# A change to a kernel

A Trainium2 kernel in raw Bass. Each change is traced through the code before it is run; then its result is given, and at the end why.

## The inputs

From the reference program:

~~~python
kernel_name = 'mk_flamingo_gated_d1_seqx_r4_c4e83a'
~~~

The reference program's inputs, by name, type and shape:

~~~text
x: float32 [8, 512, 256]
ctx_1024: float32 [8, 512, 256]
g_xattn: float32 [1]
g_ffn: float32 [1]
L0_xattn_Wq: float32 [256, 256]
L0_xattn_Wk: float32 [256, 256]
L0_xattn_Wv: float32 [256, 256]
L0_xattn_Wo: float32 [256, 256]
L0_ffn_Wg: float32 [256, 8]
L0_ffn_bg: float32 [8]
L0_ffn_W1: float32 [8, 256, 256]
L0_ffn_b1: float32 [8, 256]
L0_ffn_W2: float32 [8, 256, 256]
L0_ffn_b2: float32 [8, 256]
~~~

## The kernel

This version passes the check below. Parts that the changes do not touch are left out, as marked.

~~~python
from contextlib import ExitStack
import concourse.bass as bass
from concourse import mybir
ALU = mybir.AluOpType
ACT = mybir.ActivationFunctionType
AX = mybir.AxisListType
F32 = mybir.dt.float32
BF16 = mybir.dt.bfloat16
I32 = mybir.dt.int32
U32 = mybir.dt.uint32
P = 128
D = 256
KC = D // P
H = 16
EPS = 1e-5
GB = 4
T8 = 8
T_DVE = 4
E = 8
RING = 8
ROW = D + 4
C_ID, C_TRI, C_MASK, C_REV, C_BASE, C_TRI8 = 0, P, 2 * P, 2 * P + 8, 2 * P + 16, 2 * P + 24
C_TOK = C_TRI8 + 64
C_NUM = C_TOK + 32
C_BLK = C_NUM + 32
def wait(eng, sem, value):
    if isinstance(value, int) and value <= 0:
        return
    eng.wait_ge(sem, value)
def wait_apart(eng, sem, value, passed):
    if isinstance(value, int) and value <= 0:
        return
    eng.wait_ge(sem, value)
    eng.sem_inc(passed, 1)
class Steps:
    def __init__(self, eng, sem, call, per_call):
        self.eng, self.sem, self.base, self.per, self.at = eng, sem, call * per_call, per_call, 0
    def then(self, ins, passed=None):
        ins.then_inc(self.sem, 1)
        self.at += 1
        assert self.at <= self.per
        if passed is None:
            self.eng.wait_ge(self.sem, self.base + self.at)
        else:
            wait_apart(self.eng, self.sem, self.base + self.at, passed)
def flamingo_block(nc, x, ctx_t, g_x, g_f, w_qkvo, wg, bg, w1b, w2, b2, consts, out):
    tokens = x.shape[0]
    tiles = tokens // P
    pairs = tiles // 2
    region = tokens + P
    blocks = tiles + E
    x_v = x.rearrange("(p j) d -> p j d", p=P)
    rows = nc.dram_tensor("routed_rows", (E * region + P, ROW), F32).ap()
    with ExitStack() as stack:
        def sb(name, shape, dt=F32):
            return stack.enter_context(nc.sbuf_tensor("sb_" + name, shape, dt))
        def ps(name, shape):
            return stack.enter_context(nc.psum_tensor("ps_" + name, shape, F32))
        def sem(name):
            return stack.enter_context(nc.semaphore(name))
        cst = sb("cst", [P, C_BLK + blocks])
        wt = sb("wt", [P, 4, KC, D])
        wg_sb = sb("wg", [P, KC, E])
        bg_sb = sb("bg", [P, E])
        w2_sb = sb("w2", [P, E, KC, D])
        b2_sb = sb("b2", [P, E, D])
        gates = sb("gates", [P, 2])
        tg = sb("tg", [P, 2])
        tri = sb("tri", [P, P], BF16)
        ones = sb("ones", [P, P], BF16)
        neg_half = sb("neg_half", [P, 2])
        x_sb = sb("x", [P, tiles, D])
        ct = sb("ct", [P, KC, 2, P])
        st = sb("st", [P, 2, 6])
        mv = sb("mv", [P, 2, 2])
# ... lines 76 to 95 left out
        ot = sb("ot", [P, KC, 2, P])
        xs = sb("xs", [P, 2, ROW])
        st1 = sb("st1", [P, 2, 6])
        ve1 = sb("ve1", [P, 2])
        x1n = sb("x1n", [P, 2, D])
        x1t = sb("x1t", [P, KC, 2, P])
        lg = sb("lg", [P, 2, E])
        lm = sb("lm", [P, 2])
        le = sb("le", [P, 2, E])
        lw = sb("lw", [P, 2])
        oh = sb("oh", [P, 2, E])
        oh_b = sb("oh_b", [P, 2, E], BF16)
        base = sb("base", [P, E])
        rb = sb("rb", [P, 2, E])
        tot = sb("tot", [P, 2, E])
        pos = sb("pos", [P, 2])
        pos_i = sb("pos_i", [P, 2], U32)
        pad_row = sb("pad_row", [P, ROW])
        pad_i = sb("pad_i", [P, E], I32)
        cnt = sb("cnt", [P, E])
        nbm = sb("nbm", [P, E, 32])
        nb = sb("nb", [P, E])
        cmm = sb("cmm", [P, E, E])
        cum = sb("cum", [P, 2, E])
        org = sb("org", [P, E])
        bm = sb("bm", [P, 3, blocks, E])
        br = sb("br", [P, 4, blocks])
        tab = sb("tab", [P, 2, blocks], I32)
        w1_sb = [sb(f"w1_{i}", [P, KC * D + KC]) for i in range(RING)]
        xb = [sb(f"xb_{i}", [P, ROW]) for i in range(RING)]
        xbn = [sb(f"xbn_{i}", [P, D]) for i in range(2)]
        xbt = [sb(f"xbt_{i}", [P, KC, P]) for i in range(2)]
        ht = [sb(f"ht_{i}", [P, KC, P]) for i in range(2)]
        yo = [sb(f"yo_{i}", [P, D]) for i in range(2)]
        yf = [sb(f"yf_{i}", [P, D]) for i in range(2)]
        tok_i = [sb(f"tok_i_{i}", [P, 1], U32) for i in range(2)]
        tr = [ps(f"tr{i}", [P, 512]) for i in range(2)]
        pr = [ps(f"pr{i}", [P, 512]) for i in range(2)]
        s_ps = ps("s", [P, 1024])
        o_ps = ps("o", [P, 1024])
        cst_in, wt_in, gate_in, late_in = sem("cst_in"), sem("wt_in"), sem("gate_in"), sem("late_in")
        x_in, ct_in = sem("x_in"), sem("ct_in")
# ... lines 138 to 145 left out
        qt_out, kt_out, vt_out = sem("qt_out"), sem("kt_out"), sem("vt_out")
        kb_done, vb_done = sem("kb_done"), sem("vb_done")
        score_done = sem("score_done")
        max_done, sub_done, exp_done = sem("max_done"), sem("sub_done"), sem("exp_done")
        at_done, at_out = sem("at_done"), sem("at_out")
        sum_done, inv_done, rt_done = sem("sum_done"), sem("inv_done"), sem("rt_done")
        av_done = sem("av_done")
        om_done = sem("om_done")
        cn_done, ot_done, ot_out, wo_done = sem("cn_done"), sem("ot_done"), sem("ot_out"), sem("wo_done")
        res_step, res_var, res_pow, res_done = sem("res_step"), sem("res_var"), sem("res_pow"), sem("res_done")
        x1t_done, x1t_out, lg_done = sem("x1t_done"), sem("x1t_out"), sem("lg_done")
        pick_step, oh_done, rank_done = sem("pick_step"), sem("oh_done"), sem("rank_done")
        pos_step, rank_read, pos_done = sem("pos_step"), sem("rank_read"), sem("pos_done")
        routed = sem("routed")
        pad_done, pad_in = sem("pad_done"), sem("pad_in")
        tab_step, tab_done = sem("tab_step"), sem("tab_done")
        xb_in = [sem(f"xb_in{i}") for i in range(RING)]
        w1_in = [sem(f"w1_in{i}") for i in range(RING)]
        xbn_done, xbt_done, xbt_out = sem("xbn_done"), sem("xbt_done"), sem("xbt_out")
        h_done, gelu_done = sem("h_done"), sem("gelu_done")
        y_done, yb_done, yf_done = sem("y_done"), sem("yb_done"), sem("yf_done")
        stored = [sem(f"stored{i}") for i in range(2)]
        ident = cst[:, C_ID:C_ID + P]
        block = stack.enter_context(nc.Block())
        def slots(eng, pre, slot):
            pre()
            slot(0)
            slot(1)
            with eng.Fori(2, pairs - 1) as k:
                slot(k)
            slot(pairs - 1)
            slot(pairs)
            slot(pairs + 1)
        def has(k, shift):
            return not isinstance(k, int) or 0 <= k + shift < pairs
        def block_slots(eng, slot, skew):
            for b in range(RING):
                slot(b, b, 0)
            with eng.Fori(1, blocks // RING - 1) as turn:
                for q in range(RING):
                    slot(RING * turn + q, q, turn)
            for b in range(blocks - RING, blocks + skew):
                slot(b, b % RING, b // RING)
        @block.sync
        def _(sp):
            def pre():
                sp.dma_start(cst[:], consts).then_inc(cst_in, 16)
                sp.dma_start(x_sb[:, 0:2, :], x_v[:, 0:2, :]).then_inc(x_in, 16)
                sp.dma_start(ct[:].rearrange("p a b c -> p (a b c)"), ctx_t[0]).then_inc(ct_in, 16)
                sp.dma_start(wt[:], w_qkvo).then_inc(wt_in, 16)
                sp.dma_start(gates[:, 0:1], g_x.partition_broadcast(P)).then_inc(gate_in, 16)
                sp.dma_start(gates[:, 1:2], g_f.partition_broadcast(P)).then_inc(gate_in, 16)
                sp.dma_start(wg_sb[:], wg).then_inc(gate_in, 16)
                sp.dma_start(bg_sb[:], bg.partition_broadcast(P)).then_inc(gate_in, 16)
            def load(n):
                sp.wait_ge(x_in, 16 * n)
                sp.dma_start(x_sb[:, bass.ds(2 * n, 2), :], x_v[:, bass.ds(2 * n, 2), :]).then_inc(x_in, 16)
                sp.wait_ge(v_done, n)
                sp.dma_start(ct[:].rearrange("p a b c -> p (a b c)"),
                             ctx_t[bass.ds(n, 1)].rearrange("a p f -> p (a f)")).then_inc(ct_in, 16)
            pre()
            load(1)
            sp.wait_ge(consts_ok, 1)
            sp.dma_start(rows[E * region:E * region + P, :], pad_row[:]).then_inc(pad_in, 16)
            sp.dma_start(w2_sb[:], w2).then_inc(late_in, 16)
            sp.dma_start(b2_sb[:].rearrange("p e d -> p (e d)"), b2.partition_broadcast(P)).then_inc(late_in, 16)
            with sp.Fori(2, pairs) as n:
                load(n)
            sp.wait_ge(pad_done, 1)
            for e in range(E):
                row = sp.value_load(pad_i[0:1, e:e + 1], min_val=0, max_val=E * region)
                sp.dma_start(rows[bass.ds(row, P), :], pad_row[:]).then_inc(pad_in, 16)
            sp.wait_ge(tab_done, 1)
            sp.wait_ge(routed, 32 * pairs)
            sp.wait_ge(pad_in, 16 * (E + 1))
            def fetch(b, q, turn):
                row = sp.value_load(tab[0:1, 0, bass.ds(b, 1)], min_val=0, max_val=E * region)
                ex = sp.value_load(tab[0:1, 1, bass.ds(b, 1)], min_val=0, max_val=E - 1)
                wait(sp, yf_done, b - RING + 1)
                sp.dma_start(xb[q][:], rows[bass.ds(row, P), :]).then_inc(xb_in[q], 16)
                wait(sp, gelu_done, b - RING + 1)
                sp.dma_start(w1_sb[q][:], w1b[bass.ds(ex, 1)].rearrange("a p f -> p (a f)")).then_inc(w1_in[q], 16)
            block_slots(sp, fetch, 0)
            for i in range(2):
                sp.wait_ge(stored[i], 8 * blocks)
        @block.tensor
        def _(pe):
            def transpose_x(n):
                pe.wait_ge(ln_done, n + 1)
                wait(pe, qt_out, n)
                for kc in range(KC):
                    for s in range(2):
                        q = (kc * 2 + s) * P
                        last = pe.transpose(tr[0][:, q:q + P], xn[:, s, kc * P:(kc + 1) * P], ident)
                last.then_inc(xt_done, 1)
            def project(src, w, bank, done):
                for s in range(2):
                    for kc in range(KC):
                        last = pe.matmul(pr[bank][:, s * D:(s + 1) * D], lhsT=src[:, kc, s, :],
                                         rhs=wt[:, w, kc, :], start=(kc == 0), stop=(kc == KC - 1))
                last.then_inc(done, 1)
            def project_k(n):
                pe.wait_ge(ct_in, 16 * (n + 1))
                wait(pe, yq_out, n)
                wait(pe, oh_done, n - 2)
                project(ct, 1, 1, k_done)
            def project_v(n):
                wait(pe, yv_out, n)
                wait(pe, rank_read, n - 2)
                project(ct, 2, 0, v_done)
            def project_q(n):
                pe.wait_ge(xt_out, n + 1)
                pe.wait_ge(yk_out, n + 1)
                project(xt, 0, 1, q_done)
            def transpose_y(y, bank, done):
                for g in range(GB):
                    last = pe.transpose(tr[bank][:, g * P:(g + 1) * P],
                                        y[:, T8 * g:T8 * (g + 1), :].rearrange("p t h -> p (t h)"), ident)
                last.then_inc(done, 1)
            def transpose_k(n):
                pe.wait_ge(yk_out, n + 1)
                pe.wait_ge(xt_out, n + 1)
                transpose_y(y_k, 0, kt_done)
            def transpose_v(n):
                pe.wait_ge(yv_out, n + 1)
                wait(pe, vt_out, n)
                wait(pe, ot_out, n - 1)
                transpose_y(y_v, 1, vt_done)
            def transpose_q(n):
                pe.wait_ge(yq_out, n + 1)
                pe.wait_ge(kt_out, n + 1)
                wait(pe, at_out, 2 * n - 1)
                transpose_y(y_q, 0, qt_done)
            def scores(n):
                pe.wait_ge(qt_out, n + 1)
                pe.wait_ge(kb_done, 2 * n + 2)
                wait(pe, sub_done, 2 * n)
                if isinstance(n, int) and n == 0:
                    pe.wait_ge(zero_ok, 1)
                for s in range(2):
                    for g in range(GB):
                        for c in range(4):
                            i = (g * 4 + c) * 2 + s
                            q = s * 512 + g * P
                            last = pe.matmul(s_ps[32 * c:32 * c + H, q:q + P], lhsT=qt[:, i, :],
                                             rhs=kb[:, i, :, :].rearrange("p t j -> p (t j)"),
                                             start=True, stop=True)
                    last.then_inc(score_done, 1)
            def transpose_a(n, more):
# ... lines 295 to 304 left out
            def values(n):
                pe.wait_ge(vb_done, n + 1)
                wait(pe, om_done, 2 * n)
                for s in range(2):
                    pe.wait_ge(at_out, 2 * n + s + 1)
                    for g in range(GB):
                        for c in range(4):
                            i = (g * 4 + c) * 2 + s
                            q = s * 512 + g * P
                            last = pe.matmul(o_ps[32 * c:32 * c + H, q:q + P], lhsT=at[:, s, g, c, :],
                                             rhs=vb[:, i, :, :].rearrange("p t h -> p (t h)"),
                                             start=True, stop=True)
                    last.then_inc(av_done, 1)
            def transpose_o(n):
# ... lines 319 to 350 left out
            def ranks(n):
                pe.wait_ge(oh_done, n + 1)
                rhs = oh_b[:].rearrange("p s e -> p (s e)")
                pe.matmul(pr[0][:, 0:2 * E], lhsT=tri[:], rhs=rhs, start=True, stop=True)
                pe.matmul(pr[0][:, 2 * E:4 * E], lhsT=ones[:], rhs=rhs, start=True, stop=True).then_inc(rank_done, 1)
            def slot(k):
                more = has(k, 1)
                if has(k, 0):
                    scores(k)
                if has(k, -2):
                    ranks(k - 2)
                if more:
                    transpose_x(k + 1)
                    project_k(k + 1)
                if has(k, -1):
                    transpose_o(k - 1)
                if more:
                    project_v(k + 1)
                    transpose_k(k + 1)
                    project_q(k + 1)
                    transpose_v(k + 1)
                if has(k, -1):
                    project_o(k - 1, more)
                if has(k, 0):
                    transpose_a(k, more)
                if more:
                    transpose_q(k + 1)
                if has(k, 0):
                    values(k)
                if has(k, -1):
                    transpose_x1(k - 1, 2 * k + 2 if has(k, 0) else 2 * pairs)
                    logits(k - 1, more)
            def pre():
                pe.wait_ge(cst_in, 16)
                transpose_x(0)
                pe.wait_ge(wt_in, 16)
                project_k(0)
                project_v(0)
                transpose_k(0)
                project_q(0)
                transpose_v(0)
                transpose_q(0)
                pe.wait_ge(gate_in, 64)
                pe.wait_ge(consts_ok, 1)
            slots(pe, pre, slot)
            def transpose_b(b, i):
                pe.wait_ge(xbn_done, b + 1)
                wait(pe, xbt_out, b - 1)
                for kc in range(KC):
                    last = pe.transpose(tr[i][:, kc * P:(kc + 1) * P], xbn[i][:, kc * P:(kc + 1) * P], ident)
                last.then_inc(xbt_done, 1)
            def layer1(b, q, turn):
                i = q % 2
                pe.wait_ge(xbt_out, b + 1)
                pe.wait_ge(w1_in[q], 16 * (turn + 1))
                wait(pe, gelu_done, b - 1)
                for ic in range(KC):
                    for kc in range(KC):
                        last = pe.matmul(pr[i][:, ic * P:(ic + 1) * P],
                                         lhsT=w1_sb[q][:, kc * D + ic * P:kc * D + (ic + 1) * P],
                                         rhs=xbt[i][:, kc, :], start=(kc == 0), stop=(kc == KC - 1))
                last.then_inc(h_done, 1)
            def layer2(b, i):
                ex = pe.value_load(tab[0:1, 1, bass.ds(b, 1)], min_val=0, max_val=E - 1)
                pe.wait_ge(gelu_done, b + 1)
                wait(pe, yb_done, b - 1)
                for ic in range(KC):
                    last = pe.matmul(o_ps[:, 512 * i:512 * i + D], lhsT=ht[i][:, ic, :],
                                     rhs=w2_sb[:, bass.ds(ex, 1), ic, :].rearrange("p a d -> p (a d)"),
                                     start=(ic == 0), stop=(ic == KC - 1))
                last.then_inc(y_done, 1)
            pe.wait_ge(late_in, 32)
            pe.wait_ge(tab_done, 1)
            transpose_b(0, 0)
            transpose_b(1, 1)
            def expert_slot(b, q, turn):
                i = q % 2
                known = isinstance(b, int)
                if not known or b < blocks:
                    layer1(b, q, turn)
                if not known or b > 0:
                    layer2(b - 1, 1 - i)
                if not known or b + 2 < blocks:
                    transpose_b(b + 2, i)
            block_slots(pe, expert_slot, 1)
        @block.scalar
        def _(act):
            def copy_xt(n):
                act.wait_ge(xt_done, n + 1)
                wait(act, q_done, n)
                act.copy(xt[:].rearrange("p a b c -> p (a b c)"), tr[0][:]).then_inc(xt_out, 1)
            def copy_qt(n):
                act.wait_ge(qt_done, n + 1)
                wait(act, score_done, 2 * n)
                act.copy(qt[:].rearrange("p a b -> p (a b)"), tr[0][:]).then_inc(qt_out, 1)
            def copy_kt(n):
                act.wait_ge(kt_done, n + 1)
                wait(act, kb_done, 2 * n)
                act.copy(kt[:].rearrange("p a b -> p (a b)"), tr[0][:]).then_inc(kt_out, 1)
            def copy_vt(n):
                act.wait_ge(vt_done, n + 1)
                wait(act, vb_done, n)
                act.copy(vt[:].rearrange("p a b -> p (a b)"), tr[1][:]).then_inc(vt_out, 1)
            def spread(dst, src, first):
                for t in range(first, T8):
                    last = act.activation(dst[:, :, t, :], src[:], ACT.Copy, scale=cst[:, C_MASK + t:C_MASK + t + 1])
                return last
            def spread_k(n):
                wait(act, score_done, 2 * n)
                act.wait_ge(kt_out, n + 1)
                spread(kb, kt, T_DVE).then_inc(kb_done, 1)
            def spread_v(n):
                wait(act, av_done, 2 * n)
                act.wait_ge(vt_out, n + 1)
                spread(vb, vt, 0).then_inc(vb_done, 1)
            def exps(n, s):
                act.wait_ge(sub_done, 2 * n + s + 1)
                act.activation(pe_x[:, s, :], pe_x[:, s, :], ACT.Exp, scale=float(H) ** -0.5).then_inc(exp_done, 1)
            def copy_at(n, s):
                act.wait_ge(at_done, 2 * n + s + 1)
                wait(act, av_done, 2 * n)
                act.copy(at[:, s].rearrange("p g c i -> p (g c) i"),
                         tr[s][:].rearrange("p (q w) -> p q w", w=32)[:, :, 0:H]).then_inc(at_out, 1)
            def copy_ot(n):
                act.wait_ge(ot_done, n + 1)
                wait(act, wo_done, n)
                act.copy(ot[:].rearrange("p a b c -> p (a b c)"), tr[1][:]).then_inc(ot_out, 1)
            def copy_x1t(n):
                act.wait_ge(x1t_done, n + 1)
                wait(act, lg_done, n)
                act.copy(x1t[:].rearrange("p a b c -> p (a b c)"), tr[1][:]).then_inc(x1t_out, 1)
            def slot(k):
                more = has(k, 1)
                if has(k, 0):
                    spread_v(k)
                if more:
                    copy_xt(k + 1)
                if has(k, 0):
                    exps(k, 0)
                if has(k, -1):
                    copy_ot(k - 1)
                if has(k, 0):
                    exps(k, 1)
                if more:
                    copy_kt(k + 1)
                    spread_k(k + 1)
                    copy_vt(k + 1)
                if has(k, 0):
                    copy_at(k, 0)
                    copy_at(k, 1)
                if more:
                    copy_qt(k + 1)
                if has(k, -1):
                    copy_x1t(k - 1)
            def pre():
                act.wait_ge(gate_in, 64)
                act.activation(tg[:], gates[:], ACT.Tanh).then_inc(tanh_ok, 1)
                copy_xt(0)
                copy_kt(0)
                spread_k(0)
                copy_vt(0)
                copy_qt(0)
            slots(act, pre, slot)
            def expert_slot(b, q, turn):
                i = q % 2
                known = isinstance(b, int)
                if not known or b < blocks:
                    act.wait_ge(h_done, b + 1)
                    wait(act, y_done, b - 1)
                    for ic in range(KC):
                        last = act.activation(ht[i][:, ic, :], pr[i][:, ic * P:(ic + 1) * P], ACT.Gelu,
                                              bias=w1_sb[q][:, KC * D + ic:KC * D + ic + 1])
                    last.then_inc(gelu_done, 1)
                if not known or b + 2 < blocks:
                    copy_xbt(b + 2, i)
            def copy_xbt(b, i):
                act.wait_ge(xbt_done, b + 1)
                wait(act, h_done, b - 1)
                act.copy(xbt[i][:].rearrange("p a b -> p (a b)"), tr[i][:, 0:KC * P]).then_inc(xbt_out, 1)
            copy_xbt(0, 0)
            copy_xbt(1, 1)
            block_slots(act, expert_slot, 0)
        @block.vector
        def _(dve):
            def stats_x(n):
                step = Steps(dve, ln_step, n, 2)
                dve.wait_ge(x_in, 16 * (n + 1))
                for s in range(2):
                    last = dve.bn_stats(st[:, s, :], x_sb[:, bass.ds(2 * n + s, 1), :].rearrange("p a d -> p (a d)"))
                step.then(last, passed_dve)
                for s in range(2):
                    last = dve.bn_aggr(mv[:, s, :], st[:, s, :])
                step.then(last)
                dve.tensor_scalar(ve[:], mv[:, :, 1], EPS, None, ALU.add).then_inc(ln_var, 1)
            def norm_x(n):
                dve.wait_ge(ln_pow, n + 1)
                wait(dve, xt_done, n)
                for s in range(2):
                    last = dve.tensor_scalar(xn[:, s, :], x_sb[:, bass.ds(2 * n + s, 1), :].rearrange("p a d -> p (a d)"),
                                             mv[:, s, 0:1], rstd[:, s:s + 1], ALU.subtract, ALU.mult)
                last.then_inc(ln_done, 1)
            def turn_qk(n, done, done_t, y, bank, out_sem):
                dve.wait_ge(done, n + 1)
                wait(dve, done_t, n)
                dve.transpose(y[:].rearrange("p t h -> p h t"),
                              pr[bank][:].rearrange("p (s h i) -> p h s i", s=2, h=H)).then_inc(out_sem, 1)
# ... lines 557 to 561 left out
            def spread_k(n):
                dve.wait_ge(kt_out, n + 1)
                wait(dve, score_done, 2 * n)
                for t in range(T_DVE):
                    last = dve.tensor_scalar(kb[:, :, t, :], kt[:], cst[:, C_MASK + t:C_MASK + t + 1], None, ALU.mult)
                last.then_inc(kb_done, 1)
            def shift(n, s):
                dve.wait_ge(score_done, 2 * n + s + 1)
                sv = s_ps[:, 512 * s:512 * (s + 1)].rearrange("p (t j) -> p t j", j=H)
                dve.tensor_reduce(mx[:, s, :], sv, AX.X, ALU.max).then_inc(max_done, 1)
                wait(dve, at_done, 2 * n)
                dve.wait_ge(max_done, 2 * n + s + 1)
                dve.tensor_tensor(pe_x[:, s, :].rearrange("p (t j) -> p t j", j=H), sv,
                                  mx[:, s, :].unsqueeze(2).broadcast_to([P, 32, H]), ALU.subtract).then_inc(sub_done, 1)
            def sums(n, s):
                dve.wait_ge(exp_done, 2 * n + s + 1)
                dve.tensor_reduce(sm[:, s, :], pe_x[:, s, :].rearrange("p (t j) -> p t j", j=H), AX.X, ALU.add).then_inc(sum_done, 1)
            def invert(n):
                dve.wait_ge(sum_done, 2 * n + 2)
# ... lines 581 to 589 left out
            def residual(n):
                step = Steps(dve, res_step, n, 3)
                dve.wait_ge(wo_done, n + 1)
                wait(dve, routed, 32 * n)
                step.then(dve.scalar_tensor_tensor(xs[:, :, 0:D], pr[0][:].rearrange("p (s d) -> p s d", s=2), tg[:, 0:1],
                                                   x_sb[:, bass.ds(2 * n, 2), :], ALU.mult, ALU.add))
                for s in range(2):
                    last = dve.bn_stats(st1[:, s, :], xs[:, s, 0:D])
# ... lines 598 to 600 left out
                step.then(last)
                dve.tensor_scalar(ve1[:], xs[:, :, D + 1], EPS, None, ALU.add).then_inc(res_var, 1)
                dve.tensor_copy(xs[:, :, D + 2], cst[:, bass.ds(C_TOK + 2 * n, 2)])
            def norm_x1(n):
                dve.wait_ge(res_pow, n + 1)
                wait(dve, x1t_done, n)
                for s in range(2):
                    last = dve.tensor_scalar(x1n[:, s, :], xs[:, s, 0:D], xs[:, s, D:D + 1], xs[:, s, D + 1:D + 2],
                                             ALU.subtract, ALU.mult)
                last.then_inc(res_done, 1)
            def wide(ap):
                return ap.unsqueeze(1).broadcast_to([P, 2, E])
            def deep(ap):
                return ap.unsqueeze(2).broadcast_to([P, 2, E])
            def pick(n):
                step = Steps(dve, pick_step, n, 5)
                dve.wait_ge(lg_done, n + 1)
                step.then(dve.tensor_tensor(lg[:], pr[1][:, 0:2 * E].rearrange("p (s e) -> p s e", s=2), wide(bg_sb[:]), ALU.add))
                step.then(dve.tensor_reduce(lm[:], lg[:], AX.X, ALU.max))
                step.then(dve.tensor_tensor(lg[:], lg[:], deep(lm[:]), ALU.is_equal))
                step.then(dve.tensor_tensor(le[:], lg[:], wide(cst[:, C_REV:C_REV + E]), ALU.mult))
                step.then(dve.tensor_reduce(lw[:], le[:], AX.X, ALU.max))
                wait(dve, rank_done, n)
                dve.tensor_tensor(oh[:], le[:], deep(lw[:]), ALU.is_equal)
                dve.tensor_tensor(oh_b[:], le[:], deep(lw[:]), ALU.is_equal).then_inc(oh_done, 1)
            def place(n):
                step = Steps(dve, pos_step, n, 6)
                dve.wait_ge(rank_done, n + 1)
                dve.tensor_copy(tot[:].rearrange("p s e -> p (s e)"), pr[0][:, 2 * E:4 * E])
                step.then(dve.tensor_tensor(rb[:], pr[0][:, 0:2 * E].rearrange("p (s e) -> p s e", s=2), wide(base[:]), ALU.add))
                dve.sem_inc(rank_read, 1)
                step.then(dve.tensor_tensor(rb[:, 1, :], rb[:, 1, :], tot[:, 0, :], ALU.add))
                step.then(dve.tensor_tensor(rb[:], rb[:], oh[:], ALU.mult))
                step.then(dve.tensor_reduce(pos[:], rb[:], AX.X, ALU.add))
                dve.tensor_copy(pos_i[:], pos[:]).then_inc(pos_done, 1)
                step.then(dve.tensor_tensor(base[:], base[:], tot[:, 0, :], ALU.add))
                step.then(dve.tensor_tensor(base[:], base[:], tot[:, 1, :], ALU.add))
            def slot(k):
                more = has(k, 1)
                if has(k, 2):
                    stats_x(k + 2)
                if has(k, 0):
                    shift(k, 0)
                    shift(k, 1)
                if has(k, -2):
                    place(k - 2)
                if more:
                    turn_qk(k + 1, k_done, kt_done, y_k, 1, yk_out)
                if has(k, 2):
                    norm_x(k + 2)
                if has(k, 0):
                    sums(k, 0)
                if more:
                    turn_v(k + 1)
                if has(k, 0):
                    sums(k, 1)
                    invert(k)
                if more:
                    turn_qk(k + 1, q_done, qt_done, y_q, 1, yq_out)
                    spread_k(k + 1)
                if has(k, -1):
                    residual(k - 1)
                    norm_x1(k - 1)
                if has(k, 0):
                    turn_o(k)
                if has(k, -1):
                    pick(k - 1)
            def pre():
                step = Steps(dve, setup_step, 0, 2)
                dve.memset(neg_half[:], -0.5)
                dve.memset(xs[:], 0.0)
                dve.memset(ones[:], 1.0)
                dve.memset(pad_row[:], 0.0)
                dve.memset(s_ps[:], 0.0)
                step.then(dve.memset(o_ps[:], 0.0))
                dve.memset(pad_row[:, D + 2:D + 3], 2.0 * tokens)
                dve.wait_ge(cst_in, 16)
                dve.tensor_copy(tri[:], cst[:, C_TRI:C_TRI + P])
                step.then(dve.tensor_copy(base[:], cst[:, C_BASE:C_BASE + E]))
                dve.sem_inc(zero_ok, 1)
                dve.sem_inc(consts_ok, 1)
                stats_x(0)
                norm_x(0)
                turn_qk(0, k_done, kt_done, y_k, 1, yk_out)
                turn_v(0)
                turn_qk(0, q_done, qt_done, y_q, 1, yq_out)
                stats_x(1)
                norm_x(1)
                spread_k(0)
                dve.wait_ge(gate_in, 64)
                dve.wait_ge(tanh_ok, 1)
            pre()
            slot(0)
            slot(1)
            with dve.Fori(2, pairs - 2) as k:
                slot(k)
            for k in range(pairs - 2, pairs + 2):
                slot(k)
            step = Steps(dve, tab_step, 0, 17)
            step.then(dve.tensor_tensor(cnt[:], base[:], cst[:, C_BASE:C_BASE + E], ALU.subtract))
            dve.tensor_copy(pad_i[:], base[:]).then_inc(pad_done, 1)
            step.then(dve.tensor_tensor(nbm[:], cnt[:].unsqueeze(2).broadcast_to([P, E, 32]),
                                        cst[:, C_NUM:C_NUM + 32].unsqueeze(1).broadcast_to([P, E, 32]), ALU.is_gt))
            step.then(dve.tensor_reduce(nb[:], nbm[:], AX.X, ALU.add))
            step.then(dve.tensor_tensor(cmm[:], nb[:].unsqueeze(1).broadcast_to([P, E, E]),
                                        cst[:, C_TRI8:C_TRI8 + 64].rearrange("p (a b) -> p a b", a=E), ALU.mult))
            step.then(dve.tensor_reduce(cum[:, 0, :], cmm[:], AX.X, ALU.add))
            step.then(dve.tensor_tensor(cum[:, 1, :], cum[:, 0, :], nb[:], ALU.subtract))
            step.then(dve.scalar_tensor_tensor(org[:], cum[:, 1, :], -float(P), cst[:, C_BASE:C_BASE + E], ALU.mult, ALU.add))
            bnum = cst[:, C_BLK:C_BLK + blocks]
            def be(ap):
                return ap.unsqueeze(1).broadcast_to([P, blocks, E])
            wb = bnum.unsqueeze(2).broadcast_to([P, blocks, E])
            step.then(dve.tensor_tensor(bm[:, 0], be(cum[:, 0, :]), wb, ALU.is_le))
            step.then(dve.tensor_tensor(bm[:, 1], be(cum[:, 1, :]), wb, ALU.is_le))
            step.then(dve.tensor_tensor(bm[:, 1], bm[:, 1], bm[:, 0], ALU.subtract))
            step.then(dve.tensor_tensor(bm[:, 2], bm[:, 1], be(org[:]), ALU.mult))
            step.then(dve.tensor_reduce(br[:, 0:3], bm[:], AX.X, ALU.add))
            dve.tensor_scalar(tab[:, 1, :], br[:, 0, :], float(E - 1), None, ALU.min)
            step.then(dve.tensor_scalar(br[:, 3, :], bnum, float(P), -float(E * region), ALU.mult, ALU.add))
            step.then(dve.tensor_tensor(br[:, 3, :], br[:, 3, :], br[:, 1, :], ALU.mult))
            step.then(dve.tensor_tensor(br[:, 3, :], br[:, 3, :], br[:, 2, :], ALU.add))
            step.then(dve.tensor_scalar(tab[:, 0, :], br[:, 3, :], float(E * region), None, ALU.add))
            dve.sem_inc(tab_done, 1)
            def norm_b(b, q, turn):
                i = q % 2
                dve.wait_ge(xb_in[q], 16 * (turn + 1))
                wait(dve, xbt_done, b - 1)
                dve.tensor_scalar(xbn[i][:], xb[q][:, 0:D], xb[q][:, D:D + 1], xb[q][:, D + 1:D + 2],
                                  ALU.subtract, ALU.mult).then_inc(xbn_done, 1)
            def finish(b, q, nth):
                i = q % 2
                ex = dve.value_load(tab[0:1, 1, bass.ds(b, 1)], min_val=0, max_val=E - 1)
                dve.wait_ge(y_done, b + 1)
                wait(dve, stored[i], 16 * nth)
                dve.tensor_tensor(yo[i][:], o_ps[:, 512 * i:512 * i + D],
                                  b2_sb[:, bass.ds(ex, 1), :].rearrange("p a d -> p (a d)"), ALU.add).then_inc(yb_done, 1)
                dve.tensor_copy(tok_i[i][:], xb[q][:, D + 2:D + 3])
                dve.wait_ge(yb_done, b + 1)
                dve.scalar_tensor_tensor(yf[i][:], yo[i][:], tg[:, 1:2], xb[q][:, 0:D], ALU.mult, ALU.add).then_inc(yf_done, 1)
            dve.wait_ge(late_in, 32)
            for b in range(3):
                norm_b(b, b, 0)
            def expert_slot(b, q, turn):
                known = isinstance(b, int)
                if not known or b + 3 < blocks:
                    norm_b(b + 3, (q + 3) % RING, turn + (q + 3) // RING)
                if not known or b > 0:
                    finish(b - 1, (q - 1) % RING, RING // 2 * turn + (q - 1) // 2)
            block_slots(dve, expert_slot, 1)
        @block.gpsimd
        def _(pool):
            def pow_x(n):
                pool.wait_ge(ln_var, n + 1)
                pool.tensor_tensor(rstd[:], ve[:], neg_half[:], ALU.pow).then_inc(ln_pow, 1)
            def pow_x1(n):
                pool.wait_ge(res_var, n + 1)
                pool.tensor_tensor(xs[:, :, D + 1], ve1[:], neg_half[:], ALU.pow).then_inc(res_pow, 1)
            def divide(n):
                pool.wait_ge(rt_done, n + 1)
                pool.wait_ge(om_done, 2 * n + 2)
                wait(pool, ot_done, n)
                for s in range(2):
                    last = pool.tensor_tensor(cn[:, s], om[:, s, :, 0:H],
                                              rt[:, s, 0:H].unsqueeze(1).broadcast_to([P, H, H]), ALU.mult)
                last.then_inc(cn_done, 1)
            def route(n):
                pool.wait_ge(pos_done, n + 1)
                wait_apart(pool, res_done, n + 1, passed_pool)
                for s in range(2):
                    pool.indirect_dma_start(rows, bass.IndirectOffsetOnAxis(ap=pos_i[:, s:s + 1], axis=0),
                                            xs[:, s, :], None).then_inc(routed, 16)
            def slot(k):
                if has(k, 2):
                    pow_x(k + 2)
                if has(k, -1):
                    divide(k - 1)
                if has(k, -2):
                    route(k - 2)
                if has(k, -1):
                    pow_x1(k - 1)
            pool.wait_ge(consts_ok, 1)
            pow_x(0)
            pow_x(1)
            slot(0)
            slot(1)
            with pool.Fori(2, pairs - 2) as k:
                slot(k)
            for k in range(pairs - 2, pairs + 2):
                slot(k)
            def store(b, q, turn):
                i = q % 2
                wait_apart(pool, yf_done, b + 1, passed_pool)
                pool.indirect_dma_start(out, bass.IndirectOffsetOnAxis(ap=tok_i[i][:, 0:1], axis=0),
                                        yf[i][:], None, bounds_check=tokens - 1, oob_is_err=False).then_inc(stored[i], 16)
            block_slots(pool, store, 0)
def kernel(x, ctx_1024, g_xattn, g_ffn, L0_xattn_Wq, L0_xattn_Wk, L0_xattn_Wv, L0_xattn_Wo, L0_ffn_Wg,
           L0_ffn_bg, L0_ffn_W1, L0_ffn_b1, L0_ffn_W2, L0_ffn_b2):
    import concourse.bacc as bacc
    import numpy as np
    from concourse.bass_utils import run_bass_kernel_spmd
    a = {k: np.asarray(v) for k, v in locals().items() if k in (
        "x", "ctx_1024", "g_xattn", "g_ffn", "L0_xattn_Wq", "L0_xattn_Wk", "L0_xattn_Wv", "L0_xattn_Wo",
        "L0_ffn_Wg", "L0_ffn_bg", "L0_ffn_W1", "L0_ffn_b1", "L0_ffn_W2", "L0_ffn_b2")}
    shape = a["x"].shape
    tokens = shape[0] * shape[1]
    tiles = tokens // P
    pairs = tiles // 2
    region = tokens + P
    blocks = tiles + E
    def chunked(w):
        return np.moveaxis(w.reshape(w.shape[:-2] + (KC, P, w.shape[-1])), -3, -2)
    ctx_t = a["ctx_1024"].reshape(P, pairs, 2, KC, P).transpose(1, 4, 3, 2, 0).reshape(pairs, P, KC * 2 * P)
    w_qkvo = np.stack([chunked(a[f"L0_xattn_W{n}"].T) for n in "qkvo"], axis=1)
    w1 = chunked(a["L0_ffn_W1"]).reshape(E, P, KC * D)
    b1 = a["L0_ffn_b1"].reshape(E, KC, P).transpose(0, 2, 1)
    w1b = np.concatenate([w1, b1], axis=2)
    w2 = chunked(a["L0_ffn_W2"]).transpose(1, 0, 2, 3)
    p = np.arange(P)
    consts = np.zeros((P, C_BLK + blocks), np.float32)
    consts[:, C_ID:C_ID + P] = np.eye(P)
    consts[:, C_TRI:C_TRI + P] = p[:, None] < p[None, :]
    consts[:, C_MASK:C_MASK + T8] = (p[:, None] // H) == np.arange(T8)[None, :]
    consts[:, C_REV:C_REV + E] = E - np.arange(E)
    consts[:, C_BASE:C_BASE + E] = region * np.arange(E)
    consts[:, C_TRI8:C_TRI8 + E * E] = (np.arange(E)[None, :] <= np.arange(E)[:, None]).reshape(-1)
    consts[:, C_TOK:C_TOK + tiles] = tiles * p[:, None] + np.arange(tiles)[None, :]
    consts[:, C_NUM:C_NUM + 32] = P * np.arange(32)
    consts[:, C_BLK:C_BLK + blocks] = np.arange(blocks)
    ins = {
        "x_in": a["x"].reshape(tokens, D), "ctx_in": ctx_t, "gx_in": a["g_xattn"], "gf_in": a["g_ffn"],
        "wqkvo_in": w_qkvo, "wg_in": chunked(a["L0_ffn_Wg"]), "bg_in": a["L0_ffn_bg"], "w1_in_": w1b,
        "w2_in": w2, "b2_in": a["L0_ffn_b2"].reshape(-1), "consts_in": consts,
    }
    ins = {k: np.ascontiguousarray(v) for k, v in ins.items()}
    nc = bacc.Bacc("TRN2", target_bir_lowering=False, num_devices=1)
    aps = [nc.dram_tensor(k, v.shape, mybir.dt.from_np(v.dtype), kind="ExternalInput").ap() for k, v in ins.items()]
    out = nc.dram_tensor("out_rows", (tokens, D), F32, kind="ExternalOutput").ap()
    flamingo_block(nc, *aps, out)
    r = run_bass_kernel_spmd(nc, [ins], core_ids=[0])
    return r.results[0]["out_rows"].reshape(shape)
~~~

## The check

Each version is built for the chip and then run in the instruction-level simulator with its race detector on. The run must end, and the outputs must be finite and agree with the reference within bounds. A version can fail by a data race, a semaphore race, a deadlock, NaN or inf, wrong values, a read of memory that it has not written, or a refusal by the build. The simulator fills memory that was never written with NaN and refuses most reads of bytes that still belong to an earlier tile.

## Change 1, to the kernel above

~~~diff
--- before.py
+++ after.py
@@ -23,6 +23,7 @@
 C_TOK = C_TRI8 + 64
 C_NUM = C_TOK + 32
 C_BLK = C_NUM + 32
+C_END = C_BLK + 4
 def wait(eng, sem, value):
     if isinstance(value, int) and value <= 0:
         return
@@ -47,10 +48,10 @@
     tokens = x.shape[0]
     tiles = tokens // P
     pairs = tiles // 2
-    region = tokens + P
-    blocks = tiles + E
+    region = P + tokens
+    blocks = tiles + E - 1
     x_v = x.rearrange("(p j) d -> p j d", p=P)
-    rows = nc.dram_tensor("routed_rows", (E * region + P, ROW), F32).ap()
+    rows = nc.dram_tensor("routed_rows", (E * region, ROW), F32).ap()
     with ExitStack() as stack:
         def sb(name, shape, dt=F32):
             return stack.enter_context(nc.sbuf_tensor("sb_" + name, shape, dt))
@@ -58,7 +59,7 @@
             return stack.enter_context(nc.psum_tensor("ps_" + name, shape, F32))
         def sem(name):
             return stack.enter_context(nc.semaphore(name))
-        cst = sb("cst", [P, C_BLK + blocks])
+        cst = sb("cst", [P, C_END])
         wt = sb("wt", [P, 4, KC, D])
         wg_sb = sb("wg", [P, KC, E])
         bg_sb = sb("bg", [P, E])
@@ -111,16 +112,19 @@
         pos = sb("pos", [P, 2])
         pos_i = sb("pos_i", [P, 2], U32)
         pad_row = sb("pad_row", [P, ROW])
-        pad_i = sb("pad_i", [P, E], I32)
         cnt = sb("cnt", [P, E])
         nbm = sb("nbm", [P, E, 32])
         nb = sb("nb", [P, E])
         cmm = sb("cmm", [P, E, E])
         cum = sb("cum", [P, 2, E])
         org = sb("org", [P, E])
-        bm = sb("bm", [P, 3, blocks, E])
-        br = sb("br", [P, 4, blocks])
-        tab = sb("tab", [P, 2, blocks], I32)
+        fin = sb("fin", [P, E])
+        past = sb("past", [P, 2, E])
+        mine = sb("mine", [P, 2, E])
+        at_row = sb("at_row", [P, 2, E])
+        tab_f = sb("tab_f", [P, 2, 2, 32])
+        tab_t = sb("tab_t", [P, 2, 64])
+        tab = sb("tab", [P, 2, 64], I32)
         w1_sb = [sb(f"w1_{i}", [P, KC * D + KC]) for i in range(RING)]
         xb = [sb(f"xb_{i}", [P, ROW]) for i in range(RING)]
         xbn = [sb(f"xbn_{i}", [P, D]) for i in range(2)]
@@ -157,7 +161,7 @@
         pick_step, oh_done, rank_done = sem("pick_step"), sem("oh_done"), sem("rank_done")
         pos_step, rank_read, pos_done = sem("pos_step"), sem("rank_read"), sem("pos_done")
         routed = sem("routed")
-        pad_done, pad_in = sem("pad_done"), sem("pad_in")
+        pad_in = sem("pad_in")
         tab_step, tab_done = sem("tab_step"), sem("tab_done")
         xb_in = [sem(f"xb_in{i}") for i in range(RING)]
         w1_in = [sem(f"w1_in{i}") for i in range(RING)]
@@ -181,10 +185,10 @@
         def block_slots(eng, slot, skew):
             for b in range(RING):
                 slot(b, b, 0)
-            with eng.Fori(1, blocks // RING - 1) as turn:
+            with eng.Fori(1, blocks // RING) as turn:
                 for q in range(RING):
                     slot(RING * turn + q, q, turn)
-            for b in range(blocks - RING, blocks + skew):
+            for b in range(blocks - blocks % RING, blocks + skew):
                 slot(b, b % RING, b // RING)
         @block.sync
         def _(sp):
@@ -206,28 +210,22 @@
             pre()
             load(1)
             sp.wait_ge(consts_ok, 1)
-            sp.dma_start(rows[E * region:E * region + P, :], pad_row[:]).then_inc(pad_in, 16)
+            sp.dma_start(rows.rearrange("(e r) w -> r e w", e=E)[0:P],
+                         pad_row[:].unsqueeze(1).broadcast_to([P, E, ROW])).then_inc(pad_in, 16)
             sp.dma_start(w2_sb[:], w2).then_inc(late_in, 16)
             sp.dma_start(b2_sb[:].rearrange("p e d -> p (e d)"), b2.partition_broadcast(P)).then_inc(late_in, 16)
             with sp.Fori(2, pairs) as n:
                 load(n)
-            sp.wait_ge(pad_done, 1)
-            for e in range(E):
-                row = sp.value_load(pad_i[0:1, e:e + 1], min_val=0, max_val=E * region)
-                sp.dma_start(rows[bass.ds(row, P), :], pad_row[:]).then_inc(pad_in, 16)
             sp.wait_ge(tab_done, 1)
             sp.wait_ge(routed, 32 * pairs)
-            sp.wait_ge(pad_in, 16 * (E + 1))
+            sp.wait_ge(pad_in, 16)
             def fetch(b, q, turn):
-                row = sp.value_load(tab[0:1, 0, bass.ds(b, 1)], min_val=0, max_val=E * region)
-                ex = sp.value_load(tab[0:1, 1, bass.ds(b, 1)], min_val=0, max_val=E - 1)
+                row = sp.value_load(tab[0:1, 0, bass.ds(b, 1)], min_val=0, max_val=(E - 1) * region + tokens)
                 wait(sp, yf_done, b - RING + 1)
                 sp.dma_start(xb[q][:], rows[bass.ds(row, P), :]).then_inc(xb_in[q], 16)
-                wait(sp, gelu_done, b - RING + 1)
-                sp.dma_start(w1_sb[q][:], w1b[bass.ds(ex, 1)].rearrange("a p f -> p (a f)")).then_inc(w1_in[q], 16)
             block_slots(sp, fetch, 0)
             for i in range(2):
-                sp.wait_ge(stored[i], 8 * blocks)
+                sp.wait_ge(stored[i], 16 * ((blocks + 1 - i) // 2))
         @block.tensor
         def _(pe):
             def transpose_x(n):
@@ -523,10 +521,19 @@
                     last.then_inc(gelu_done, 1)
                 if not known or b + 2 < blocks:
                     copy_xbt(b + 2, i)
+                if not known or 0 < b and b + RING - 1 < blocks:
+                    fetch_w1(b + RING - 1, (q - 1) % RING)
+            def fetch_w1(b, q):
+                ex = act.value_load(tab[0:1, 1, bass.ds(b, 1)], min_val=0, max_val=E - 1)
+                wait(act, gelu_done, b - RING + 1)
+                act.dma_start(w1_sb[q][:], w1b[bass.ds(ex, 1)].rearrange("a p f -> p (a f)")).then_inc(w1_in[q], 16)
             def copy_xbt(b, i):
                 act.wait_ge(xbt_done, b + 1)
                 wait(act, h_done, b - 1)
                 act.copy(xbt[i][:].rearrange("p a b -> p (a b)"), tr[i][:, 0:KC * P]).then_inc(xbt_out, 1)
+            act.wait_ge(tab_done, 1)
+            for b in range(RING):
+                fetch_w1(b, b)
             copy_xbt(0, 0)
             copy_xbt(1, 1)
             block_slots(act, expert_slot, 0)
@@ -670,6 +677,7 @@
                 dve.memset(neg_half[:], -0.5)
                 dve.memset(xs[:], 0.0)
                 dve.memset(ones[:], 1.0)
+                dve.memset(tab_f[:], 0.0)
                 dve.memset(pad_row[:], 0.0)
                 dve.memset(s_ps[:], 0.0)
                 step.then(dve.memset(o_ps[:], 0.0))
@@ -696,31 +704,33 @@
                 slot(k)
             for k in range(pairs - 2, pairs + 2):
                 slot(k)
-            step = Steps(dve, tab_step, 0, 17)
+            step = Steps(dve, tab_step, 0, 13)
             step.then(dve.tensor_tensor(cnt[:], base[:], cst[:, C_BASE:C_BASE + E], ALU.subtract))
-            dve.tensor_copy(pad_i[:], base[:]).then_inc(pad_done, 1)
             step.then(dve.tensor_tensor(nbm[:], cnt[:].unsqueeze(2).broadcast_to([P, E, 32]),
                                         cst[:, C_NUM:C_NUM + 32].unsqueeze(1).broadcast_to([P, E, 32]), ALU.is_gt))
             step.then(dve.tensor_reduce(nb[:], nbm[:], AX.X, ALU.add))
             step.then(dve.tensor_tensor(cmm[:], nb[:].unsqueeze(1).broadcast_to([P, E, E]),
                                         cst[:, C_TRI8:C_TRI8 + 64].rearrange("p (a b) -> p a b", a=E), ALU.mult))
             step.then(dve.tensor_reduce(cum[:, 0, :], cmm[:], AX.X, ALU.add))
+            dve.tensor_scalar(fin[:], base[:], -float(P), None, ALU.add)
+            def block_number(half, times_p):
+                at_c = C_BLK + 2 * half + times_p
+                return cst[:, at_c:at_c + 1]
+            for half in range(2):
+                dve.tensor_scalar(past[:, half], cum[:, 0, :], block_number(half, 0), None, ALU.is_le)
             step.then(dve.tensor_tensor(cum[:, 1, :], cum[:, 0, :], nb[:], ALU.subtract))
             step.then(dve.scalar_tensor_tensor(org[:], cum[:, 1, :], -float(P), cst[:, C_BASE:C_BASE + E], ALU.mult, ALU.add))
-            bnum = cst[:, C_BLK:C_BLK + blocks]
-            def be(ap):
-                return ap.unsqueeze(1).broadcast_to([P, blocks, E])
-            wb = bnum.unsqueeze(2).broadcast_to([P, blocks, E])
-            step.then(dve.tensor_tensor(bm[:, 0], be(cum[:, 0, :]), wb, ALU.is_le))
-            step.then(dve.tensor_tensor(bm[:, 1], be(cum[:, 1, :]), wb, ALU.is_le))
-            step.then(dve.tensor_tensor(bm[:, 1], bm[:, 1], bm[:, 0], ALU.subtract))
-            step.then(dve.tensor_tensor(bm[:, 2], bm[:, 1], be(org[:]), ALU.mult))
-            step.then(dve.tensor_reduce(br[:, 0:3], bm[:], AX.X, ALU.add))
-            dve.tensor_scalar(tab[:, 1, :], br[:, 0, :], float(E - 1), None, ALU.min)
-            step.then(dve.tensor_scalar(br[:, 3, :], bnum, float(P), -float(E * region), ALU.mult, ALU.add))
-            step.then(dve.tensor_tensor(br[:, 3, :], br[:, 3, :], br[:, 1, :], ALU.mult))
-            step.then(dve.tensor_tensor(br[:, 3, :], br[:, 3, :], br[:, 2, :], ALU.add))
-            step.then(dve.tensor_scalar(tab[:, 0, :], br[:, 3, :], float(E * region), None, ALU.add))
+            dve.tensor_reduce(tab_f[:, 1, :, 0], past[:], AX.X, ALU.add)
+            for half in range(2):
+                dve.scalar_tensor_tensor(at_row[:, half], org[:], block_number(half, 1), fin[:], ALU.add, ALU.min)
+                last = dve.scalar_tensor_tensor(mine[:, half], cum[:, 1, :], block_number(half, 0), past[:, half],
+                                                ALU.is_le, ALU.subtract)
+            step.then(last)
+            step.then(dve.tensor_tensor(at_row[:], at_row[:], mine[:], ALU.mult))
+            dve.tensor_reduce(tab_f[:, 0, :, 0], at_row[:], AX.X, ALU.add)
+            step.then(dve.tensor_scalar(tab_f[:, 1, :, 0], tab_f[:, 1, :, 0], float(E - 1), None, ALU.min))
+            step.then(dve.transpose(tab_t[:].rearrange("p a b -> p (a b)"), tab_f[:].rearrange("p a h b -> p (a h b)")))
+            step.then(dve.tensor_copy(tab[:], tab_t[:]))
             dve.sem_inc(tab_done, 1)
             def norm_b(b, q, turn):
                 i = q % 2
@@ -806,8 +816,7 @@
     tokens = shape[0] * shape[1]
     tiles = tokens // P
     pairs = tiles // 2
-    region = tokens + P
-    blocks = tiles + E
+    region = P + tokens
     def chunked(w):
         return np.moveaxis(w.reshape(w.shape[:-2] + (KC, P, w.shape[-1])), -3, -2)
     ctx_t = a["ctx_1024"].reshape(P, pairs, 2, KC, P).transpose(1, 4, 3, 2, 0).reshape(pairs, P, KC * 2 * P)
@@ -817,16 +826,16 @@
     w1b = np.concatenate([w1, b1], axis=2)
     w2 = chunked(a["L0_ffn_W2"]).transpose(1, 0, 2, 3)
     p = np.arange(P)
-    consts = np.zeros((P, C_BLK + blocks), np.float32)
+    consts = np.zeros((P, C_END), np.float32)
     consts[:, C_ID:C_ID + P] = np.eye(P)
     consts[:, C_TRI:C_TRI + P] = p[:, None] < p[None, :]
     consts[:, C_MASK:C_MASK + T8] = (p[:, None] // H) == np.arange(T8)[None, :]
     consts[:, C_REV:C_REV + E] = E - np.arange(E)
-    consts[:, C_BASE:C_BASE + E] = region * np.arange(E)
+    consts[:, C_BASE:C_BASE + E] = region * np.arange(E) + P
     consts[:, C_TRI8:C_TRI8 + E * E] = (np.arange(E)[None, :] <= np.arange(E)[:, None]).reshape(-1)
     consts[:, C_TOK:C_TOK + tiles] = tiles * p[:, None] + np.arange(tiles)[None, :]
     consts[:, C_NUM:C_NUM + 32] = P * np.arange(32)
-    consts[:, C_BLK:C_BLK + blocks] = np.arange(blocks)
+    consts[:, C_BLK:C_BLK + 4] = np.stack([p, P * p, p + 32, P * (p + 32)], axis=1)
     ins = {
         "x_in": a["x"].reshape(tokens, D), "ctx_in": ctx_t, "gx_in": a["g_xattn"], "gf_in": a["g_ffn"],
         "wqkvo_in": w_qkvo, "wg_in": chunked(a["L0_ffn_Wg"]), "bg_in": a["L0_ffn_bg"], "w1_in_": w1b,
~~~

### Trace

1. Hunks in order.
   - `C_END` replaces the `blocks`-wide tail of `cst` with four columns.
   - `blocks` falls by one. `rows` loses its last P rows.
   - `pad_i`, `bm`, `br` go. `fin`, `past`, `mine`, `at_row`, `tab_f`, `tab_t` come, and `tab` becomes [P, 2, 64]. `pad_done` goes.
   - `block_slots` gets new loop bounds.
   - SP: one broadcast pad DMA, no `w1` load, new final `stored` waits.
   - Scalar: `fetch_w1` and a `tab_done` wait.
   - Vector: a `tab_f` memset and a rewritten table computation.
   - Host: `C_BASE` gains P, and the four `C_BLK` columns are filled.

2. Sizes. The 32 columns of `C_TOK` and `C_NUM` fit tiles = 32, so tokens = 4096, region = 4224, pairs = 16, blocks = 39. Are 39 blocks enough? With counts c_e over eight experts, the sum of ceil(c_e/128) is at most 32 + 7 = 39. Enough.

3. Loop bounds. Head: blocks 0..7. `Fori(1, 39 // 8)` gives turns 1, 2, 3, so blocks 8..31. The tail starts at 39 - 7 = 32 and ends at 38, or 39 with skew 1. Unguarded look-ahead at b = 31 reaches `norm_b(34)`, `transpose_b(33)` and `copy_xbt(33)`, all below 39. At b = 39, q = 7 and turn = 4, so `finish(38, 6, 16 + 3)` waits for 19 earlier even stores, which is right. Final waits are 16*20 for even (0..38) and 16*19 for odd. Counts agree.

4. `fetch_w1`. Blocks 0..7 load up front; b = 7 gives a wait value of 0, which is skipped. Slots 1..7 load 8..14, slots 8..31 load 15..38, and slot 32 would load 39, which the guard excludes. Each of the 39 loads is issued once, into (b + 7) % 8 = (q - 1) % 8.
   Can a load overwrite weights in use? At slot b it waits `gelu_done` >= b, so block b-1's gelu is complete, including its bias read. That gelu followed `h_done`, so layer1 has read the slot too. The same chain contains PE's wait on `w1_in[q]`, so two loads never share that semaphore in flight. Closed.

5. Deadlock on the scalar engine? It waits `tab_done` after its own attention slots, and the vector engine raises that before needing `xbt_done`. In slot b the wait on gelu b-1 follows that gelu's issue on the same engine. SP no longer needs `pad_done`, whose increment is also gone. No cycle appears. The Trainium skill's DMA page allows plain DMAs from ACT, so the issuing engine is legal.

6. Pad DMA. The destination `[0:P]` of "(e r) w -> r e w" is [128, 8, 260], and the source `pad_row` with a zero step has the same shape. A repeated source is legal; destination elements are distinct. `consts_ok` follows the `pad_row` memsets and a step wait. `pad_in` reaches 16 once, and `fetch` waits for it. Routed rows start at e*region + 128, so pads and scatter touch disjoint rows.

7. Row range. `fin` = e*4224 + c_e, because final `base` is e*4224 + 128 + c_e. `org` is e*4224 + 128 - 128*cum1. Block j of an expert starts at min(e*4224 + 128 + 128*j, e*4224 + c_e).
   - c = 300: j = 0 at 128, j = 1 at 256, j = 2 at min(384, 300) = 300, covering 300..427, exactly the end of the data.
   - c = 5: starts at 5, reads pads 5..127 and tokens 128..132.
   - c = 4096, e = 7: last start 7*4224 + 4096, ending at 8*4224, the end of `rows`.
   All rows read were written, and the `value_load` maximum matches. Spare blocks have `mine` all zero, so row 0, which is pads, with `ex` clipped to 7. Pad token 8192 exceeds `bounds_check` and is dropped.

8. Table operands. Column C_BLK + 2*half is p, then p + 32; the next column is 128 times that. `past` counts finished experts, so its sum is the expert index. `mine` is (cum1 <= b) - (cum0 <= b), one-hot for a live block. Only partitions 0..31 matter. The Trainium skill's VectorE page says the transpose works on independent 32x32 blocks. The 128 columns are four blocks (a, half), so row 0 of `tab_t` becomes entry a*64 + half*32 + j. The reshaped [2, 64] reads block 32*half + j correctly. The zeros in `tab_f` come from the setup memset, ahead of the first setup step wait. `tab` is converted from fp32 integers below 2^24.

9. Same-engine reads after writes. Is any read ahead of its wait? `fin` and `past` precede the `cum[:, 1]` step and its wait, before `at_row` and `mine` use them. The `past` reduce precedes `step.then(last)`, ahead of the in-place min. The `at_row` reduce precedes the min's step, ahead of the transpose. Transpose and copy each wait. Steps used: 12, under the limit of 13. `tab_done` follows the last wait. Closed.

10. Overlapping last blocks. With c = 300, block 2 re-reads rows 300..383 of block 1, so the same tokens are stored twice. Are the two stores ordered? `store(b)` and `store(b+1)` use different `stored` semaphores, and the Pool waits only for `yf_done`. The Trainium skill's DMA page says queue order does not order two DMAs' writes. So the two may land in either order. Values: the same row, expert and weights enter the same per-row arithmetic, so both writers carry equal bytes.
    Would this be reported as a race? The passing code already lets the SP pad DMA on `rows` run unordered beside Pool scatters, so scatters are not charged with the whole tensor. Whether exact scattered rows are compared is not shown by the code. This remains the one open exposure.

11. Space: `bm` (3840 bytes) and `br` (640) are removed, and additions are about 512 each for `tab_f`, `tab_t` and `tab` plus small tiles. Usage shrinks. No surviving use of `pad_i` or `bnum` is printed.

12. Weighing. Indices, waits, layout and table all close. The riskiest new access is the repeated store of overlap rows into `out`; equal bytes close the values, while only exact tracking of indirect destinations would make it a data race. The forecast is a pass, with that race as the main alternative.

Verdict before the run: it passes the check (chance of passing: 75 in 100).

### Result

The version failed with a data race.

~~~text
RaceCondition: Single-core race (core 0)
WRITE(out_rows) without proper synchronization with prior op WRITE(out_rows) that updates stored1 to 32, but this WRITE only waited on stored1 >= 16. Both are SDMA packets (numbered per (queue, engine) ring, over the whole run, in the order their producers registered them): prior is packet #35 on SWDGE queue 0 (qPoolDynamic) engine 1; current is packet #36 on SWDGE queue 0 (qPoolDynamic) engine 0: different SDMA engines of one queue, and nothing but a waited semaphore orders packets across engines. Remedy: wait the earlier DMA's semaphore before issuing the later one, or keep every packet of o [cut]
Prior Instruction I-4223 :  PL DMACopy out=[dt.float32@out_rows_set:[[256, 4096], [1, 256]]] in=[dt.float32@sb_yf_1_set:[[256, 128], [1, 256]], dt.uint32@sb_tok_i_1_set:[[1, 128], [1, 1]], R[Pool_val_4095_4221]] queue=qPoolDynamic mode=Copy oob_is_err=False cce_op=AluOpType.bypass single_packet=False ant_dge_precooked=False  update:S[stored1]+=16
Current Instruction I-4228 :  PL DMACopy out=[dt.float32@out_rows_set:[[256, 4096], [1, 256]]] in=[dt.float32@sb_yf_0_set:[[256, 128], [1, 256]], dt.uint32@sb_tok_i_0_set:[[1, 128], [1, 1]], R[Pool_val_4095_4226]] queue=qPoolDynamic mode=Copy oob_is_err=False cce_op=AluOpType.bypass single_packet=False ant_dge_precooked=False  update:S[stored0]+=16
~~~

## Trying a fix

Step 10 found it. The `out_rows` write updating `stored1` to 32 is store 3; the current write on `stored0` is store 4, with no Pool wait on store 3. Packets #35 and #36 use different engines. The message's remedy is cut. A store must wait for its predecessor's completion.

~~~diff
--- before.py
+++ after.py
@@ -801,4 +801,5 @@
             def store(b, q, turn):
                 i = q % 2
+                wait(pool, stored[1 - i], 16 * (RING // 2 * turn + (q + 1) // 2))
                 wait_apart(pool, yf_done, b + 1, passed_pool)
                 pool.indirect_dma_start(out, bass.IndirectOffsetOnAxis(ap=tok_i[i][:, 0:1], axis=0),
~~~

Store b now waits for all (b + 1) // 2 earlier stores of the other parity: 32 on `stored1` for block 4, zero and skipped for block 0. A clamped block overlaps only its predecessor. Later increments of that semaphore are issued after the wait, and earlier stores need nothing from this one, so neither a semaphore race nor a deadlock appears. No tile is added. The remaining risk is a fault in later turns that the first stop hid. Chance of passing: 87 in 100.

The patched version passed the check.

The run confirms that waiting for the preceding store's completion clears the race; the patched version was not run on a chip. The patch cures the fault with more order than needed: `wait(pool, stored[1 - i], ...)` also holds stores of blocks that share no token, so neighbouring stores into `out` no longer overlap. The clamp and the rest of the change stay. The wait could stand in `finish` instead, before `yf_done`, where it would also hold the vector engine.

## Why change 1 failed

With no drain or barrier between them, two DMAs that write the same rows need a waited completion semaphore; the Trainium skill's page on DMA says that neither queue nor engine orders them. `finish` supplies such a wait only against the store two blocks back.

Before the change, blocks advanced a full 128 rows, with pads after the data, so no token had two writers. The `ALU.min` with `fin` ended that.

A chip would probably not be harmed: by the code both writers carry the same row through the same expert arithmetic, and `out` is read only after the final waits. Bit equality was not run.

The trace in hindsight. Step 10 found the overlap, the two `stored` semaphores and the missing order, then let it go: "Whether exact scattered rows are compared is not shown by the code." Its own evidence left two answers: that rows are compared, or that indirect writes are not compared at all. The forecast leaned on the second without support.

The original passing kernel lets adjacent stores into `out` be in flight together. If scatters were charged with the whole tensor, that kernel would have failed. Together with the failing run's report, that shows that rows are compared. The pass of the patched version agrees, but its stores into `out` by themselves could not tell the two kinds of tracking apart, since the patch orders every store after its predecessor.

Step 12's "equal bytes close the values" answers the wrong-values outcome, not the check's separate outcome of a data race. Step 10 also omitted that `yf_done` carries the older store's wait, which leaves the pair of b and b-1 open. The counts in steps 2, 3 and 9 hold.

To carry over. When a change makes neighbouring blocks overlap, list the destination rows each indirect store writes and find the waited semaphore between any two stores that share a row. Equal values do not supply that order.
